# Where the Pool and Activation engines wait in the "apart" B-row pipeline of the Mamba scan loop

A Trainium2 kernel in raw Bass, reviewed for correctness before it was run.

## The reference

~~~python
import numpy as np
import jax
import jax.numpy as jnp
def _softmax(x, axis=-1):
    return jax.nn.softmax(x, axis=axis)
def _gelu(x):
    return jax.nn.gelu(x, approximate=True)
def _silu(x):
    return jax.nn.silu(x)
def _sigmoid(x):
    return jax.nn.sigmoid(x)
def _layernorm(x, axis=-1, eps=1e-05):
    m = jnp.mean(x, axis=axis, keepdims=True)
    v = jnp.var(x, axis=axis, keepdims=True)
    return (x - m) / jnp.sqrt(v + eps)
def _scatter_add(tgt, idx, src, axis=0):
    return tgt.at[idx].add(src)
def _segment_sum(src, seg, n):
    return jax.ops.segment_sum(src, seg, n)
kernel_name = 'mk_macaron_d1_jaxref_r8_10580e'
def setup_inputs(seed: int=0):
    np.random.seed(seed)
    _w = jnp.asarray
    def _L0_attn_setup():
        import jax, jax.numpy as jnp
        import numpy as np
        B, L, D, N, K = (2, 256, 128, 16, 4)
        LN_EPS = 1e-05
        def _mamba_block(x, W_in, W_conv, b_conv, W_xproj, W_dt, b_dt, A_log, ln_gamma, ln_beta, W_out, b_out):
            d = x.shape[-1]
            n = A_log.shape[-1]
            k = W_conv.shape[-1]
            x_res = x
            xz = x @ W_in.T
            x_in, z = (xz[..., :d], xz[..., d:])
            xc = jax.lax.conv_general_dilated(x_in.transpose(0, 2, 1), W_conv, window_strides=(1,), padding=[(k - 1, 0)], feature_group_count=d, dimension_numbers=('NCH', 'OIH', 'NCH')) + b_conv[None, :, None]
            x_conv = xc.transpose(0, 2, 1)
            gate = jax.nn.silu(x_conv) * z
            A = -jnp.exp(A_log)
            delta = jax.nn.softplus(gate @ W_dt.T + b_dt)
            BC = gate @ W_xproj.T
            B_p, C_p = (BC[..., :n], BC[..., n:])
            delta_A = jnp.exp(jnp.einsum('bld,dn->bldn', delta, A))
            delta_B_x = jnp.einsum('bld,bln,bld->bldn', delta, B_p, gate)
            def step(h, inp):
                a, bx = inp
                h = a * h + bx
                return (h, h)
            h0 = jnp.zeros((x.shape[0], d, n), x.dtype)
            _, hs = jax.lax.scan(step, h0, (delta_A.transpose(1, 0, 2, 3), delta_B_x.transpose(1, 0, 2, 3)))
            y = jnp.einsum('lbdn,bln->bld', hs, C_p)
            y = y + x_res
            mu = y.mean(-1, keepdims=True)
            var = ((y - mu) ** 2).mean(-1, keepdims=True)
            y = (y - mu) / jnp.sqrt(var + LN_EPS) * ln_gamma + ln_beta
            return y @ W_out.T + b_out
        key = jax.random.key(seed)
        ks = jax.random.split(key, 8)
        def w(k, shape, sc=0.02):
            return jax.random.normal(k, shape, dtype=jnp.float32) * sc
        x = jax.random.normal(ks[0], (B, L, D), dtype=jnp.float32)
        W_in = w(ks[1], (2 * D, D))
        W_conv = w(ks[2], (D, 1, K))
        b_conv = jnp.zeros((D,), jnp.float32)
        W_xproj = w(ks[3], (2 * N, D))
        W_dt = w(ks[4], (D, D))
        b_dt = jnp.zeros((D,), jnp.float32)
        A_log = jnp.log(jnp.tile(jnp.arange(1, N + 1, dtype=jnp.float32), (D, 1)))
        ln_gamma = jnp.ones((D,), jnp.float32)
        ln_beta = jnp.zeros((D,), jnp.float32)
        W_out = w(ks[5], (D, D))
        b_out = jnp.zeros((D,), jnp.float32)
        return dict(x=x, W_in=W_in, W_conv=W_conv, b_conv=b_conv, W_xproj=W_xproj, W_dt=W_dt, b_dt=b_dt, A_log=A_log, ln_gamma=ln_gamma, ln_beta=ln_beta, W_out=W_out, b_out=b_out)
    _L0_attn_in = _L0_attn_setup()
    def _L0_ffn_setup():
        import jax, jax.numpy as jnp
        import numpy as np
        H = 128
        F = 512
        E = 8
        TOP_K = 2
        B, S = (1, 256)
        key = jax.random.key(seed)
        k0, k1, k2, k3 = jax.random.split(key, 4)
        hidden_states = jax.random.normal(k0, (B, S, H), dtype=jnp.float32)
        gate_w = jax.random.normal(k1, (E, H), dtype=jnp.float32) * 0.02
        gate_up_w = jax.random.normal(k2, (E, 2 * F, H), dtype=jnp.float32) * 0.02
        down_w = jax.random.normal(k3, (E, H, F), dtype=jnp.float32) * 0.02
        return {'hidden_states': hidden_states, 'gate_w': gate_w, 'gate_up_w': gate_up_w, 'down_w': down_w}
    _L0_ffn_in = _L0_ffn_setup()
    _d = {'L0_attn_x': _L0_attn_in['x'], 'L0_attn_W_in': _L0_attn_in['W_in'], 'L0_attn_W_conv': _L0_attn_in['W_conv'], 'L0_attn_b_conv': _L0_attn_in['b_conv'], 'L0_attn_W_xproj': _L0_attn_in['W_xproj'], 'L0_attn_W_dt': _L0_attn_in['W_dt'], 'L0_attn_b_dt': _L0_attn_in['b_dt'], 'L0_attn_A_log': _L0_attn_in['A_log'], 'L0_attn_ln_gamma': _L0_attn_in['ln_gamma'], 'L0_attn_ln_beta': _L0_attn_in['ln_beta'], 'L0_attn_W_out': _L0_attn_in['W_out'], 'L0_attn_b_out': _L0_attn_in['b_out'], 'L0_ffn_gate_w': _L0_ffn_in['gate_w'], 'L0_ffn_gate_up_w': _L0_ffn_in['gate_up_w'], 'L0_ffn_down_w': _L0_ffn_in['down_w']}
    _x0 = _d['L0_attn_x']
    _d['L0_attn_x'] = jax.random.normal(jax.random.fold_in(jax.random.key(seed), 1), (8, 256, 128), dtype=_x0.dtype)
    del _x0
    return _d
def reference(L0_attn_x, L0_attn_W_in, L0_attn_W_conv, L0_attn_b_conv, L0_attn_W_xproj, L0_attn_W_dt, L0_attn_b_dt, L0_attn_A_log, L0_attn_ln_gamma, L0_attn_ln_beta, L0_attn_W_out, L0_attn_b_out, L0_ffn_gate_w, L0_ffn_gate_up_w, L0_ffn_down_w):
    def _L0_attn_ref(x, W_in, W_conv, b_conv, W_xproj, W_dt, b_dt, A_log, ln_gamma, ln_beta, W_out, b_out):
        import jax, jax.numpy as jnp
        import numpy as np
        B, L, D, N, K = (2, 256, 128, 16, 4)
        LN_EPS = 1e-05
        def _mamba_block(x, W_in, W_conv, b_conv, W_xproj, W_dt, b_dt, A_log, ln_gamma, ln_beta, W_out, b_out):
            d = x.shape[-1]
            n = A_log.shape[-1]
            k = W_conv.shape[-1]
            x_res = x
            xz = x @ W_in.T
            x_in, z = (xz[..., :d], xz[..., d:])
            xc = jax.lax.conv_general_dilated(x_in.transpose(0, 2, 1), W_conv, window_strides=(1,), padding=[(k - 1, 0)], feature_group_count=d, dimension_numbers=('NCH', 'OIH', 'NCH')) + b_conv[None, :, None]
            x_conv = xc.transpose(0, 2, 1)
            gate = jax.nn.silu(x_conv) * z
            A = -jnp.exp(A_log)
            delta = jax.nn.softplus(gate @ W_dt.T + b_dt)
            BC = gate @ W_xproj.T
            B_p, C_p = (BC[..., :n], BC[..., n:])
            delta_A = jnp.exp(jnp.einsum('bld,dn->bldn', delta, A))
            delta_B_x = jnp.einsum('bld,bln,bld->bldn', delta, B_p, gate)
            def step(h, inp):
                a, bx = inp
                h = a * h + bx
                return (h, h)
            h0 = jnp.zeros((x.shape[0], d, n), x.dtype)
            _, hs = jax.lax.scan(step, h0, (delta_A.transpose(1, 0, 2, 3), delta_B_x.transpose(1, 0, 2, 3)))
            y = jnp.einsum('lbdn,bln->bld', hs, C_p)
            y = y + x_res
            mu = y.mean(-1, keepdims=True)
            var = ((y - mu) ** 2).mean(-1, keepdims=True)
            y = (y - mu) / jnp.sqrt(var + LN_EPS) * ln_gamma + ln_beta
            return y @ W_out.T + b_out
        return _mamba_block(x, W_in, W_conv, b_conv, W_xproj, W_dt, b_dt, A_log, ln_gamma, ln_beta, W_out, b_out)
    def _L0_ffn_ref(hidden_states, gate_w, gate_up_w, down_w):
        import jax, jax.numpy as jnp
        import numpy as np
        H = 128
        F = 512
        E = 8
        TOP_K = 2
        B, S = (1, 256)
        b, s, h = hidden_states.shape
        x = hidden_states.reshape(-1, h)
        router_logits = x @ gate_w.T
        probs = jax.nn.softmax(router_logits.astype(jnp.float32), axis=-1)
        topw, sel = jax.lax.top_k(probs, TOP_K)
        topw = topw / jnp.sum(topw, axis=-1, keepdims=True)
        topw = topw.astype(x.dtype)
        combine = jnp.sum(jax.nn.one_hot(sel, E, dtype=x.dtype) * topw[..., None], axis=1)
        gu = jnp.einsum('th,efh->etf', x, gate_up_w)
        gate, up = (gu[..., :F], gu[..., F:])
        hact = up * jax.nn.gelu(gate, approximate=False)
        expert_out = jnp.einsum('etf,ehf->eth', hact, down_w)
        out = jnp.einsum('eth,te->th', expert_out, combine)
        return out.reshape(b, s, h)
    x = L0_attn_x
    x = x + 0.5 * _L0_ffn_ref(_layernorm(x, axis=-1), L0_ffn_gate_w, L0_ffn_gate_up_w, L0_ffn_down_w)
    x = x + _L0_attn_ref(_layernorm(x, axis=-1), L0_attn_W_in, L0_attn_W_conv, L0_attn_b_conv, L0_attn_W_xproj, L0_attn_W_dt, L0_attn_b_dt, L0_attn_A_log, L0_attn_ln_gamma, L0_attn_ln_beta, L0_attn_W_out, L0_attn_b_out)
    x = x + 0.5 * _L0_ffn_ref(_layernorm(x, axis=-1), L0_ffn_gate_w, L0_ffn_gate_up_w, L0_ffn_down_w)
    return x
_drawn_inputs = setup_inputs
def setup_inputs(seed=0):
    import zlib
    import numpy as np
    out = dict(_drawn_inputs(seed))
    spreads = {'L0_attn_b_conv': (0.0, 0.8),
     'L0_attn_b_dt': (0.0, 0.8),
     'L0_attn_ln_gamma': (1.0, 0.2),
     'L0_attn_ln_beta': (0.0, 0.322),
     'L0_attn_b_out': (0.0, 0.1)}
    factors = {'L0_attn_W_in': 8.0,
     'L0_attn_W_conv': 8.0,
     'L0_attn_W_xproj': 8.0,
     'L0_attn_W_dt': 8.0,
     'L0_attn_A_log': 8.0,
     'L0_ffn_gate_w': 8.0,
     'L0_ffn_gate_up_w': 7.05,
     'L0_ffn_down_w': 7.071}
    for name, (base, spread) in spreads.items():
        noise = np.random.default_rng([zlib.crc32(name.encode()), seed]).standard_normal(out[name].shape)
        drawn = base * np.exp(spread * noise) if base else spread * noise
        out[name] = jnp.asarray(drawn.astype(out[name].dtype))
    for name, factor in factors.items():
        out[name] = (out[name] * factor).astype(out[name].dtype)
    return out
~~~

## The kernel before

This version passed the check below.

Parts that the change does not touch are left out, as marked.

~~~python
from contextlib import ExitStack
import concourse.bass as bass
from concourse import mybir
ALU = mybir.AluOpType
ACT = mybir.ActivationFunctionType
AX = mybir.AxisListType
F32 = mybir.dt.float32
F32R = mybir.dt.float32r
BF16 = mybir.dt.bfloat16
I32 = mybir.dt.int32
I16 = mybir.dt.int16
U32 = mybir.dt.uint32
P = 128
B, L, D = 8, 256, 128
T = B * L
DR = D + 2
C = T // P
GROUPS, GC = 4, C // 4
GT = GC * P
E, F, TOPK = 8, 512, 2
FC = F // P
J = TOPK * C
NT = (T * TOPK - E) // P + E
RING = 6
H_ROWS, ROWS_AHEAD = 3, 3
UNROLL = 6
HEAD, TAIL = 6, 3
LOOPS = (NT - TAIL - HEAD) // UNROLL
TURN_AHEAD, DOWN_AFTER = 2, 2
X_SLOTS, W_SLOTS, H_SLOTS = 3, 3, 3
assert TURN_AHEAD == 2 and DOWN_AFTER == 2 and TURN_AHEAD < TAIL and DOWN_AFTER <= HEAD
PUT_AFTER = RING + TURN_AHEAD + DOWN_AFTER
PER_SLOT = tuple(len(range(r, NT, RING)) for r in range(RING))
HALVES = slice(0, F // 2), slice(F // 2, F)
GU = 2 * F
WCOLS = GU + FC * D
N = 16
TAPS = 4
PAD = TAPS
BLEN = L + PAD
EPS = 1e-5
BC_PARTS = 3
BCR = BC_PARTS * 2 * N
IN_BANK, Z_BANK, DECAY_BANK = 2, 4, 4
DT_BANK, BC_BANK = 6, 7
Y_AFTER = 2
APART = 3, 8
PE_APART_AT, ACT_APART_AT, POOL_APART_AT = (9, 12), (10, 13), (14, 2)
PE_BC_AT, ACT_HI_AT, DVE_LO_AT, PE_DT_AT = 2, 5, 6, 5
ACT_ABS_AT, ACT_RELU_AT, ACT_EXP_AT, ACT_LN_AT = 7, 8, 10, 11
POOL_DELTA_AT, POOL_GATE_AT = 11, 12
Y_BANK = (0, 1, 3, 6)
OUT_BANK = (2, 0, 4, 5)
ONEHOT_BANK = 3
POOL_ADDS = 2
ROUTER_BANK = 7
ROWS_FROM, ROWS_STEPS = 4, 8
TURN_BANK = 0
LOGITS_BANK = 2
CENTRED_BANK = 6
FAR = -3e38
START_BANK = 7
PIECES = (((0, 0, 2), (0, 2, 4), (1, 0, 4), (2, 0, 4), (3, 0, 4)),
          ((0, 0, 2), (0, 2, 4), (1, 0, 4), (2, 0, 4), (3, 0, 2), (3, 2, 4)))
X_BANK, GATE_BANK, UP_BANK, RESULT_BANK = (0, 7), (1, 3), (2, 6), (4, 5)
SETUP_BANK = 3, 1, 7
SPARE_BANK = 6
PREFIX_BANK = 1
B_LAG, C_LAG = 5, 4
DOWN_PARTS = (None, 0, 4), (0, 4, 6), (2, 6, 8)
JQ = 2
K_IDENT, K_CENTRE, K_GATE = 0, P, 2 * P
K_FIRST = K_GATE + E
K_TRI = K_FIRST + 8
K_IOTA = K_TRI + P // 2
K_TILES = K_IOTA + P * JQ // 2
K_BLOCK = K_TILES + NT * JQ // 2
K_TILE = K_BLOCK + J // 2
K_P = K_TILE + NT
K_SEL = K_P + 1
K_ORDER = K_SEL + 2 * N
K_COLS = K_ORDER + E
V_BCONV, V_BDT, V_GAMMA, V_BETA, V_CONV = 0, 1, 2, 3, 4
V_ALOG = V_CONV + TAPS
V_COLS = V_ALOG + N
M_INX, M_INZ, M_DT, M_OUT, M_BOUT, M_BC = 0, D, 2 * D, 3 * D, 4 * D, 5 * D
M_COLS = M_BC + BCR
assert GU == 2 * FC * D
assert HEAD + LOOPS * UNROLL == NT - TAIL and UNROLL % RING == 0 and UNROLL % 6 == 0
def past(value):
    return not isinstance(value, int) or value > 0
def tile_steps(engine, step):
    for i in range(HEAD):
# ... lines 94 to 100 left out
def lags_of_step(i):
    if isinstance(i, int) and i < DOWN_AFTER:
        return ()
    if isinstance(i, int) and i == NT - 2:
        return 2, 1
    if isinstance(i, int) and i == NT - 1:
        return 1,
    return DOWN_AFTER,
def is_apart(q, n):
    return n in APART and not (isinstance(q, int) and q == 0)
def products(q, n):
    if isinstance(q, int) and q == 0:
        return n + 1
    return q * (N - len(APART)) + len(APART) + n + 1 - sum(a < n for a in APART)
# ... lines 115 to 118 left out
def within(t):
    return not isinstance(t, int) or t < NT
def macaron_block(nc, x_in, experts_in, consts_in, vectors_in, mats_in, out):
    with ExitStack() as ctx:
        def sb(name, shape, dt=F32):
            return ctx.enter_context(nc.sbuf_tensor(name, shape, dt))
        def sem(name):
            return ctx.enter_context(nc.semaphore(name))
        x_dram = [nc.dram_tensor(f"x_rows_{l}", (T, DR), F32).ap() for l in range(2)]
        y_dram = [nc.dram_tensor(f"expert_rows_{l}", (TOPK * T, D), F32).ap() for l in range(2)]
        ps = ctx.enter_context(nc.psum_tensor("ps", [P, 8, 512], F32))
# ... lines 130 to 196 left out
        JP = J // GROUPS
        PAIRS, PAIRS_G = J // JQ, JP // JQ
# ... lines 199 to 270 left out
        cb_added, decay_padded = sem("cb_added"), sem("decay_padded")
        delta_ready, dg_ready = sem("delta_ready"), sem("dg_ready")
        b_spread, c_spread, c_copied, decay_ready = sem("b_spread"), sem("c_spread"), sem("c_copied"), sem("decay_ready")
        bx_ready, h_ready, hc_ready, hc_summed = sem("bx_ready"), sem("h_ready"), sem("hc_ready"), sem("hc_summed")
        apart_made, apart_copied, apart_ready = sem("apart_made"), sem("apart_copied"), sem("apart_ready")
        yT_ready, y_turned, out_done = sem("yT_ready"), sem("y_turned"), sem("out_done")
        out_added, out_summed, sum_copied = sem("out_added"), sem("out_summed"), sem("sum_copied")
# ... lines 278 to 286 left out
        def y_bank(q):
            if isinstance(q, int):
                return ps[:, 7 - q % 2, :]
            return ps[:, bass.ds(q + 5, 1), :].rearrange("p o t -> p (o t)")
        def next_bank(q):
            if isinstance(q, int):
                return ps[:, 7 - (q + 1) % 2, :]
            return ps[:, bass.ds(q * -1 + 8, 1), :].rearrange("p o t -> p (o t)")
        def group_cols(q):
            return slice(q * GT, (q + 1) * GT) if isinstance(q, int) else bass.ds(q * GT, GT)
        def grp(g):
            return slice(g * GC, (g + 1) * GC)
# ... lines 299 to 304 left out
        def _(sp):
# ... lines 306 to 311 left out
            for l in range(2):
                rows = x_dram[l].rearrange("(p c) d -> p c d", p=P)
                y_rows = y_dram[l].rearrange("(p c k) d -> p c k d", k=TOPK, p=P)
                for g in range(GROUPS):
                    sp.wait_ge(row_rstd_ready, l * GROUPS + g + 1)
                    if l:
                        sp.wait_ge(row_mean_ready, 2)
                    if l and g >= POOL_ADDS:
                        sp.wait_ge(sum_copied, g - POOL_ADDS + 1)
                    sp.dma_start(rows[:, grp(g), :], x[:, grp(g), :]).then_inc(x_stored[g], 16)
                if l == 0:
                    for after, first, last in DOWN_PARTS:
                        if after is not None:
                            sp.wait_ge(gathered[after], 16)
                        sp.dma_start(w_down[:, first:last], experts_in[:, first:last, GU:WCOLS]).then_inc(down_loaded, 16)
                    sp.wait_ge(gathered[RING - 1], 16)
                    sp.dma_start(mats[:], mats_in).then_inc(mats_in_s, 16)
                    sp.dma_start(vectors[:], vectors_in).then_inc(vectors_in_s, 16)
                for r in range(RING):
                    sp.wait_ge(scattered[r], 16 * (l + 1) * PER_SLOT[r])
                for i, (g, a, b) in enumerate(PIECES[l]):
                    sp.dma_start(ybuf[g][:, a:b], y_rows[:, g * GC + a:g * GC + b]).then_inc(y_loaded[l][i], 16)
            for i, (g, a, b) in enumerate(PIECES[1]):
                sp.wait_ge(x_moved, len(PIECES[0]) + i + 1)
                sp.dma_start(out[:, g * GC + a:g * GC + b, :], xn[:, g * GC + a:g * GC + b, :]).then_inc(stored, 16)
            sp.wait_ge(stored, 16 * len(PIECES[1]))
        @block.gpsimd
        def _(pool):
            order = [0]
            def chain(ins):
                order[0] += 1
                ins.then_inc(pool_order, 1)
                pool.wait_ge(pool_order, order[0])
            pool.memset(ones_b[:], 1.0)
            pool.memset(ones_f[:], 1.0)
            pool.memset(picked[:, C, :], 0.0)
            pool.memset(neg_one[:], -1.0)
            pool.memset(centred_gate[:, E:E + 1], -1.0 / D)
            pool.memset(eps[:], EPS)
            pool.memset(xnT[:, :, 0:PAD], 0.0).then_inc(xnT_padded, 1)
            chain(pool.memset(neg_half[:], -0.5))
            def rsqrt(g):
                v = grp(g)
                pool.wait_ge(var_ready, GROUPS + g + 1)
                pool.tensor_tensor(rstd[:, v], var_e[:, v], neg_half[:, v], ALU.pow).then_inc(rstd_ready, 1)
            def first_row_rstd(g, groups):
                v = slice(g * GC, (g + groups) * GC)
                pool.wait_ge(var_ready, g + groups)
                pool.tensor_tensor(row_rstd[:, v], var_e[:, v], neg_half[:, v], ALU.pow).then_inc(row_rstd_ready, groups)
            def second_row_rstd(g):
                v = grp(g)
                pool.wait_ge(row_var_made, g + 1)
                pool.tensor_tensor(row_rstd[:, v], row_var_e[:, v], neg_half[:, v], ALU.pow).then_inc(row_rstd_ready, 1)
            def add_output(q):
                pool.wait_ge(out_scaled_s, q + 1)
                pool.tensor_tensor(rows_of(q), rows_of(q), out_scaled[:, q].rearrange("p (c d) -> p c d", c=GC),
                                   ALU.add).then_inc(out_added, 1)
            def ffn(l):
                t0 = l * NT
                def get(t):
                    r = t % RING
                    if t >= RING:
                        pool.wait_ge(rows_normal[r], l * PER_SLOT[r] + t // RING)
                    pool.indirect_dma_start(
                        out=xg[:, r, :], out_offset=None, in_=x_dram[l],
                        in_offset=bass.IndirectOffsetOnAxis(ap=get_i[:, t:t + 1].bitcast(U32), axis=0),
                        bounds_check=T - 1, oob_is_err=False).then_inc(gathered[r], 16)
                def put(t):
                    pool.wait_ge(y_ready, t0 + t + 1)
                    pool.indirect_dma_start(
                        out=y_dram[l], in_=ysb[:, t % RING, :], in_offset=None,
                        out_offset=bass.IndirectOffsetOnAxis(ap=put_i[:, t:t + 1].bitcast(U32), axis=0),
                        bounds_check=TOPK * T - 1, oob_is_err=False).then_inc(scattered[t % RING], 16)
                for g in range(GROUPS):
                    pool.wait_ge(x_stored[g], 16 * (l + 1))
                pool.wait_ge(index_ready, l + 1)
                for t in range(RING):
                    get(t)
                for t in range(RING, NT + PUT_AFTER):
                    if t < NT:
                        get(t)
                    if t >= PUT_AFTER:
                        put(t - PUT_AFTER)
            def mamba():
                for g in range(GROUPS):
                    rsqrt(g)
                pool.wait_ge(setup_copied, 3)
                pool.wait_ge(xn_ready, GROUPS)
                pool.tensor_tensor(x[:, :, 0:D], x[:, :, 0:D], spread(out_c[:], 1, [P, C, D]), ALU.add).then_inc(cb_added, 1)
                pool.wait_ge(cb_added, 1)
                def add_delta(q):
                    pool.tensor_tensor(delta[:, group_cols(q)], delta[:, group_cols(q)], soft, ALU.add
                                       ).then_inc(delta_ready, 1)
                def gate_delta(q):
                    pool.tensor_tensor(gate[:, group_cols(q)], gate[:, group_cols(q)], delta[:, group_cols(q)], ALU.mult
                                       ).then_inc(dg_ready, 1)
                def times_apart(q, i):
                    pool.wait_ge(apart_copied, q * 2 + (i - 1))
                    pool.tensor_tensor(bx_apart[:, i, :], b_apart[:, i, :], gate[:, group_cols(q)], ALU.mult
                                       ).then_inc(apart_ready, 1)
                def before(q, n):
                    if n == POOL_DELTA_AT:
                        pool.wait_ge(log_done, q + 2)
                    if n == POOL_GATE_AT:
                        pool.wait_ge(delta_ready, q + 2)
                def prepare(q, n):
                    if n == POOL_DELTA_AT:
                        add_delta(q + 1)
                    if n == POOL_GATE_AT:
                        gate_delta(q + 1)
                    if n == POOL_APART_AT[0]:
                        pool.wait_ge(dg_ready, q + 2)
                        times_apart(q + 1, 0)
                def step(k, n, ring_new):
                    pool.wait_ge(h_ready, k + 1)
                    pool.wait_ge(c_copied, k + 1)
                    if not ring_new:
                        pool.wait_ge(hc_summed, k - 3)
                    pool.tensor_tensor(hc[:, n % 4, :], hs[:, n % 4, :], c_row[:, n % 4, :],
                                       ALU.mult).then_inc(hc_ready, 1)
                for n in range(N):
                    before(0, n)
                    step(n, n, n < 4)
                    prepare(0, n)
                with pool.Fori(1, GROUPS - 1) as q:
                    for n in range(N):
                        before(q, n)
                        step(q * N + n, n, False)
                        if n == POOL_APART_AT[1]:
                            times_apart(q, 1)
                        prepare(q, n)
                for n in range(N):
                    step((GROUPS - 1) * N + n, n, False)
                    if n == POOL_APART_AT[1]:
                        times_apart(GROUPS - 1, 1)
            for g in range(0, GROUPS, 2):
                first_row_rstd(g, 2)
            ffn(0)
            mamba()
            for q in range(POOL_ADDS):
                add_output(q)
            for g in range(GROUPS):
                second_row_rstd(g)
            ffn(1)
        @block.scalar
        def _(act):
            def copy_turned(s, g):
                act.wait_ge(xn_turned, s * GROUPS + g + 1)
                nc.scalar.copy(batch_pair(g), ps[:, TURN_BANK + g % 2, :].rearrange("p (b t) -> p b t", b=2)
                               ).then_inc(xnT_ready, 1)
            order = [0]
            def y_rstd(q):
                act.wait_ge(yvar_ready, q + 1)
                nc.scalar.activation(log_y[:, grp(q)], var_y[:, grp(q)], ACT.Ln).then_inc(log_y_made, 1)
                act.wait_ge(log_y_made, q + 1)
                nc.scalar.activation(yrstd[:, grp(q)], log_y[:, grp(q)], ACT.Exp, scale=-0.5).then_inc(yrstd_ready, 1)
            def scale_output(q):
                act.wait_ge(yrstd_ready, q + 1)
                act.wait_ge(out_done, q + 1)
                for c in range(GC):
                    i = nc.scalar.activation(out_scaled[:, q, c * P:(c + 1) * P], ps[:, OUT_BANK[q], c * P:(c + 1) * P],
                                             ACT.Copy, scale=yrstd[:, q * GC + c:q * GC + c + 1])
                i.then_inc(out_scaled_s, 1)
            def copy_sum(q):
                act.wait_ge(out_summed, q - POOL_ADDS + 1)
                nc.scalar.copy(rows_of(q), ps[:, OUT_BANK[q], :].rearrange("p (c d) -> p c d", c=GC)).then_inc(sum_copied, 1)
            def square_rows(q):
                if q < POOL_ADDS:
                    act.wait_ge(out_added, q + 1)
                else:
                    act.wait_ge(out_summed, q - POOL_ADDS + 1)
                act.wait_ge(row_mean_ready, 1)
                for c in range(GC):
                    at = q * GC + c
                    rows = x[:, at, 0:D] if q < POOL_ADDS else ps[:, OUT_BANK[q], c * P:(c + 1) * P]
                    i = nc.scalar.activation(out_scaled[:, q, c * P:(c + 1) * P], rows, ACT.Square,
                                             bias=new_mean[:, at:at + 1], accum_out=row_var[:, at:at + 1])
                i.then_inc(row_squared, 1)
            def mean_square(q):
                act.wait_ge(row_squared, q + 1)
                nc.scalar.activation(row_var_e[:, grp(q)], row_var[:, grp(q)], ACT.Identity, bias=eps[:, 0:1], scale=1.0 / D
                                     ).then_inc(row_var_made, 1)
            def scale_experts(l, i):
                g, a, b = PIECES[l][i]
                act.wait_ge(y_loaded[l][i], 16)
                act.wait_ge(half_w_ready, l + 1)
                for c in range(a, b):
                    m = nc.scalar.activation(ybuf[g][:, c, 0, :], ybuf[g][:, c, 0, :], ACT.Copy,
                                             scale=half_w[:, 0, g * GC + c:g * GC + c + 1])
                m.then_inc(y_scaled, 1)
            def load_table(function, i):
                nc.scalar.activation(table_use[:, i:i + 1], consts[:, 0:1], function)
            def row_ids(l):
                act.wait_ge(in_tile_ready, l + 1)
                nc.scalar.activation(ids_rhs[:, 1], in_tile[:], ACT.Copy, scale=consts[:, K_P:K_P + 1]).then_inc(rows_ready, 1)
            def second_weight(l):
                act.wait_ge(ldiff_ready, l + 1)
                nc.scalar.activation(e2[:], ldiff[:], ACT.Exp).then_inc(e2_ready, 1)
            def ffn(l):
                t0 = l * NT
                def x_copy(t, slot):
                    act.wait_ge(x_turned, t0 + t + 1)
                    if past(t0 + t - X_SLOTS + 1):
                        act.wait_ge(up_done, t0 + t - X_SLOTS + 1)
                    nc.scalar.copy(xT[:, slot % X_SLOTS, :], ps[:, X_BANK[slot % 2], 0:P]).then_inc(xT_ready, 1)
                def read_expert(t, slot):
                    act.reg_load(act_expert[slot % UNROLL], weights_i[0:1, bass.ds(t, 1)])
                def gate_weights(t, slot):
                    at = act.snap(act_expert[slot % UNROLL], min_val=0, max_val=E - 1) * GU
                    if past(t0 + t - W_SLOTS + 1):
                        act.wait_ge(gate_done, t0 + t - W_SLOTS + 1)
                    act.wait_ge(w_loaded, 16 * E)
                    nc.scalar.copy(w_now[:, slot % W_SLOTS, 0:F], flat_gate_up[:, bass.ds(at, F)]).then_inc(w_gate_ready, 1)
                def act_gelu(t, slot):
                    act.wait_ge(gate_done, t0 + t + 1)
                    if past(t0 + t - 1):
                        act.wait_ge(hact_done, 2 * (t0 + t - 1))
                    for half in HALVES:
                        nc.scalar.activation(gelu[:, slot % 2, half], ps[:, GATE_BANK[slot % 2], half], ACT.Gelu
                                             ).then_inc(gelu_done, 1)
                def step(i, slot, rounds):
                    if within(i + TURN_AHEAD + 1):
                        read_expert(i + TURN_AHEAD + 1, slot + TURN_AHEAD + 1)
                    act_gelu(i, slot)
                    if within(i + TURN_AHEAD):
                        gate_weights(i + TURN_AHEAD, slot + TURN_AHEAD)
                        x_copy(i + TURN_AHEAD, slot + TURN_AHEAD)
                act.wait_ge(experts_ready, l + 1)
                for t in range(TURN_AHEAD + 1):
                    read_expert(t, t)
                for t in range(TURN_AHEAD):
                    gate_weights(t, t)
                x_copy(0, 0)
                load_table(ACT.Gelu, 2 + l)
                x_copy(1, 1)
                tile_steps(act, step)
            def mamba():
                def input_silu(q):
                    act.wait_ge(conv_done, q + 1)
                    if q >= 2:
                        act.wait_ge(gate_ready, q - 1)
                    nc.scalar.activation(silu[:, q % 2, :], ps[:, IN_BANK + q % 2, :], ACT.Silu,
                                         bias=vectors[:, V_BCONV:V_BCONV + 1]).then_inc(silu_done, 1)
                def bc_hi(q, bank):
                    nc.scalar.copy(bc[:, group_cols(q)], bank[0:BCR]).then_inc(bc_hi_done, 1)
                def dt_abs(q, bank):
                    nc.scalar.activation(soft, bank, ACT.Abs, bias=vectors[:, V_BDT:V_BDT + 1])
                def dt_positive(q, bank):
                    nc.scalar.activation(delta[:, group_cols(q)], bank, ACT.Relu, bias=vectors[:, V_BDT:V_BDT + 1]
                                         ).then_inc(dt_read, 1)
                def copy_apart(q, i, bank):
                    act.wait_ge(apart_made, q * 2 + (i - 1))
                    if not (isinstance(q, int) and q == 1):
                        act.wait_ge(apart_ready, q * 2 + (i - 3))
                    nc.scalar.copy(b_apart[:, i, :], bank).then_inc(apart_copied, 1)
                def soft_exp(q):
                    nc.scalar.activation(soft, soft, ACT.Exp, scale=-1.0).then_inc(exp_done, 1)
                def soft_log(q):
                    nc.scalar.activation(soft, soft, ACT.Ln, bias=1.0).then_inc(log_done, 1)
                def before(q, n):
                    if n == ACT_HI_AT:
                        act.wait_ge(bc_made, q + 2)
                    if n == ACT_ABS_AT:
                        act.wait_ge(dt_made, q + 2)
                        act.wait_ge(delta_ready, q + 1)
                    if n == ACT_EXP_AT:
                        act.wait_ge(dt_read, q + 2)
                    if n == ACT_LN_AT:
                        act.wait_ge(exp_done, q + 2)
                    if n == N - 1:
                        act.wait_ge(delta_ready, q + 2)
                def prepare(q, n):
                    if n == ACT_HI_AT:
                        bc_hi(q + 1, next_bank(q))
                    if n == ACT_ABS_AT:
                        dt_abs(q + 1, next_bank(q))
                    if n == ACT_RELU_AT:
                        dt_positive(q + 1, next_bank(q))
                    if n in ACT_APART_AT:
                        copy_apart(q + 1, ACT_APART_AT.index(n), next_bank(q))
                    if n == ACT_EXP_AT:
                        soft_exp(q + 1)
                    if n == ACT_LN_AT:
                        soft_log(q + 1)
                act.wait_ge(setup_mm, 1)
                nc.scalar.copy(conv_w[:].rearrange("p a b -> p (a b)"), ps[:, SETUP_BANK[0], :]).then_inc(setup_copied, 1)
                act.wait_ge(setup_mm, 2)
                nc.scalar.copy(out_w[:], ps[:, SETUP_BANK[1], 0:P]).then_inc(setup_copied, 1)
                act.wait_ge(router_mm, 1)
                nc.scalar.copy(turned_out[:], ps[:, SETUP_BANK[0], 0:2 * P]).then_inc(router_copied, 1)
                act.wait_ge(router_mm, 2)
                nc.scalar.copy(out_gate[:], ps[:, SETUP_BANK[1], 0:2 * (E + 1)]).then_inc(router_copied, 1)
                for i in range(4):
                    scale_experts(0, i)
                load_table(ACT.Silu, 0)
                copy_turned(1, 0)
                scale_experts(0, 4)
                copy_turned(1, 1)
                input_silu(0)
                input_silu(1)
                copy_turned(1, 2)
                act.wait_ge(bc_made, 1)
                bc_hi(0, ps[:, BC_BANK, :])
                act.wait_ge(dt_made, 1)
                dt_abs(0, ps[:, DT_BANK, :])
                dt_positive(0, ps[:, DT_BANK, :])
                copy_turned(1, 3)
                nc.scalar.preload_act_table_set("natural_log_exp_and_others")
                act.wait_ge(dt_read, 1)
                soft_exp(0)
                act.wait_ge(exp_done, 1)
                soft_log(0)
                input_silu(2)
                input_silu(3)
                nc.scalar.preload_act_table_set("natural_log_exp_and_others")
                def decay(q, n):
                    from_delta = delta[:, bass.ds(q * GT, GT)].rearrange("p (b t) -> p b t", b=2)[:, :, 1:L]
                    to = ps[:, DECAY_BANK + n % 2, :].rearrange("p (b t) -> p b t", b=2)[:, :, 1:L]
                    nc.scalar.activation(to, from_delta, ACT.Exp, scale=neg_a[:, n:n + 1]).then_inc(decay_ready, 1)
                def copy_c(k, n, first, ring_new):
                    act.wait_ge(c_spread, k + 1)
                    if not ring_new:
                        act.wait_ge(hc_ready, k - 3)
                    if not first:
                        act.wait_ge(h_ready, k)
                    nc.scalar.copy(c_row[:, n % 4, :], ps[:, 2 + n % 2, :]).then_inc(c_copied, 1)
                act.wait_ge(decay_padded, 1)
                act.wait_ge(delta_ready, 1)
                decay(0, 0)
                act.wait_ge(decay_padded, 2)
                for n in range(N):
                    before(0, n)
                    copy_c(n, n, n < 1, n < 4)
                    decay((n + 1) // N, (n + 1) % N)
                    prepare(0, n)
                with act.Fori(1, GROUPS - 1) as q:
                    for n in range(N):
                        before(q, n)
                        copy_c(q * N + n, n, False, False)
                        decay(q + (n + 1) // N, (n + 1) % N)
                        prepare(q, n)
                for n in range(N):
                    copy_c((GROUPS - 1) * N + n, n, False, False)
                    if n + 1 < N:
                        decay(GROUPS - 1, n + 1)
            act_expert = [act.alloc_register(f"act_expert_{r}") for r in range(UNROLL)]
            act.wait_ge(gate_centred, 1)
            nc.scalar.copy(centred_gate[:, 0:E], ps[:, CENTRED_BANK, 0:E]).then_inc(centred_copied, 1)
            for g in range(GROUPS):
                copy_turned(0, g)
            row_ids(0)
# ... lines 663 to 695 left out
        def _(pe):
# ... lines 697 to 746 left out
            def ffn(l):
# ... lines 748 to 792 left out
                def step(i, slot, rounds):
                    if within(i + 1):
                        read_expert(i + 1, slot + 1)
                    gate(i, slot)
                    if isinstance(i, int) and i == 0:
                        turn_x(1, 1, 0)
                    up(i, slot)
                    if within(i + TURN_AHEAD):
                        turn_x(i + TURN_AHEAD, slot + TURN_AHEAD, rounds(TURN_AHEAD))
                    if isinstance(i, int) and i == DOWN_AFTER:
                        pe.wait_ge(down_loaded, 16 * len(DOWN_PARTS))
                    for lag in lags_of_step(i):
# ... lines 805 to 807 left out
            def mamba():
# ... lines 809 to 854 left out
                def spread_b(q, n, first=False):
                    if not first:
                        pe.wait_ge(bx_ready, bank_before(q, n))
                    pe.matmul(ps[:, n % 2, :], sel_r[0:BCR, n:n + 1].to_broadcast([BCR, P]),
                              bc[0:BCR, bass.ds(q * GT, GT)], start=True, stop=True).then_inc(b_spread, 1)
                def spread_c(q, n, first=False):
                    if not first:
                        pe.wait_ge(c_copied, q * N + n - 1)
                    pe.matmul(ps[:, 2 + n % 2, :], sel_r[0:BCR, N + n:N + n + 1].to_broadcast([BCR, P]),
                              bc[0:BCR, bass.ds(q * GT, GT)], start=True, stop=True).then_inc(c_spread, 1)
                def spread_apart(q, i, bank):
                    if i == 0:
                        pe.wait_ge(dt_read, q + 1)
                    else:
                        pe.wait_ge(apart_copied, q * 2 - 1)
                    pe.matmul(bank, sel_r[0:BCR, APART[i]:APART[i] + 1].to_broadcast([BCR, P]), bc[0:BCR, group_cols(q)],
                              start=True, stop=True).then_inc(apart_made, 1)
                def spread_ahead(q, n):
                    if not is_apart(q + (n + B_LAG) // N, (n + B_LAG) % N):
                        spread_b(q + (n + B_LAG) // N, (n + B_LAG) % N)
                    spread_c(q + (n + C_LAG) // N, (n + C_LAG) % N)
                def sum_states(q, n, first):
                    k = q * N + n
                    pe.wait_ge(hc_ready, k + 1)
                    if n == 0 and not first:
                        pe.wait_ge(apart_copied, q * 2)
                        pe.wait_ge(h_ready, (q - 1) * N + Y_AFTER + 2)
                    pe.matmul(y_bank(q), ident, hc[:, n % 4, :], start=(n == 0), stop=(n == N - 1)
                              ).then_inc(hc_summed, 1)
                def prepare(q, n):
                    if n == PE_BC_AT:
                        if isinstance(q, int) and q == 0:
                            pe.wait_ge(dt_read, 1)
                        else:
# ... lines 889 to 895 left out
                    if n in PE_APART_AT:
                        spread_apart(q + 1, PE_APART_AT.index(n), next_bank(q))
                pe.wait_ge(bc_ready, 1)
                pe.wait_ge(silu_done, GROUPS)
# ... lines 900 to 937 left out
                for n in range(N):
# ... lines 939 to 957 left out
                    sum_states(GROUPS - 1, n, False)
                    if n + B_LAG < N and not is_apart(GROUPS - 1, n + B_LAG):
                        spread_b(GROUPS - 1, n + B_LAG)
                    if n + C_LAG < N:
# ... lines 962 to 1000 left out
        def _(dve):
# ... lines 1002 to 1006 left out
            def statistics(rows, g, ready_sem, var=var_e, mean=None):
# ... lines 1008 to 1012 left out
                chain(i)
                if mean is not None:
                    dve.tensor_tensor(mean[:, grp(g)], mv[:, grp(g), 0], neg_one[:, grp(g)], ALU.mult)
                dve.tensor_tensor(var[:, grp(g)], mv[:, grp(g), 1], eps[:, grp(g)], ALU.add).then_inc(ready_sem, 1)
# ... lines 1017 to 1024 left out
            def route(l):
# ... lines 1026 to 1049 left out
                chain(dve.tensor_tensor(prod[:], top[:], spread(slot[:], 1, [P, TOPK, C, E]), ALU.mult))
                with nc.allow_low_precision(reason="one term of the sum is not 0, and it is a whole number"):
                    chain(dve.tensor_reduce(slot_i[:].rearrange("p (k c) -> p k c", k=TOPK), prod[:], AX.X, ALU.add))
                dve.tensor_scalar(slot_row[:], slot_i[:], P - 1, None, ALU.bitwise_and)
# ... lines 1054 to 1162 left out
            def mamba():
# ... lines 1164 to 1194 left out
                dve.wait_ge(delta_ready, 1)
                dve.tensor_tensor(gate[:, 0:GT], gate[:, 0:GT], delta[:, 0:GT], ALU.mult).then_inc(dg_ready, 1)
                for bank in range(2):
                    gate_product(2 + bank)
# ... lines 1199 to 1205 left out
                def b_times_input(q, n, ring_new=False):
                    if is_apart(q, n):
                        return
                    dve.wait_ge(b_spread, products(q, n))
                    if not ring_new:
                        dve.wait_ge(h_ready, q * N + n - 3)
                    dve.tensor_tensor(bx[n % 4], ps[:, n % 2, :], gate[:, bass.ds(q * GT, GT)],
                                      ALU.mult).then_inc(bx_ready, 1)
                def scan(q, n, first):
                    k = q * N + n
                    i = APART.index(n) if is_apart(q, n) else None
                    if i is None:
                        dve.wait_ge(bx_ready, products(q, n))
                    else:
                        dve.wait_ge(apart_ready, q * 2 + (i - 1))
                    dve.wait_ge(decay_ready, k + 1)
                    if not first:
                        dve.wait_ge(hc_ready, k - 3)
                    dve.tensor_tensor_scan(hs[:, n % 4, :], ps[:, DECAY_BANK + n % 2, :],
                                           bx[n % 4] if i is None else bx_apart[:, i, :], 0.0,
                                           ALU.mult, ALU.add).then_inc(h_ready, 1)
                def prepare(q, n):
                    if n == DVE_LO_AT:
                        bc_lo(q + 1, next_bank(q))
                dve.wait_ge(dg_ready, 1)
                b_times_input(0, 0, True)
                for n in range(N):
                    if n == N - 1:
                        scan(0, n, False)
                        dve.wait_ge(dg_ready, 2)
                    b_times_input((n + 1) // N, (n + 1) % N, n + 1 < 4)
                    prepare(0, n)
                    if n < N - 1:
                        scan(0, n, n < 4)
                with dve.Fori(1, GROUPS - 1) as q:
                    for n in range(N):
                        if n == N - 1:
                            scan(q, n, False)
                            dve.wait_ge(dg_ready, q + 2)
                        b_times_input(q + (n + 1) // N, (n + 1) % N)
                        prepare(q, n)
# ... lines 1247 to 1299 left out
_INS = ["x_rows", "experts", "consts", "vectors", "mats"]
# ... lines 1301 to 1319 left out
def kernel(**inputs):
# ... lines 1321 to 1338 left out
    args = [nc.dram_tensor(f"in_{k}", arrays[k].shape, mybir.dt.from_np(arrays[k].dtype), kind="ExternalInput").ap()
            for k in _INS]
    args.append(nc.dram_tensor("out_rows", (P, C, D), F32, kind="ExternalOutput").ap())
# ... lines 1342 to 1345 left out
~~~

## The change

The change gathers the semaphore waits of the apart path (state rows 3 and 8, whose B product is made on Pool from a copy by the scalar engine) into the `before` hooks, beside the other waits of a step. `copy_apart` and `times_apart` then become bare instructions. Thresholds are rewritten from the prepared group `q + 1` to the current group `q`, and the last group on Pool gets its own explicit wait. Each step thus does its waiting up front and runs its instructions back to back.

~~~diff
--- before.py
+++ after.py
@@ -405,23 +405,26 @@
                 def gate_delta(q):
                     pool.tensor_tensor(gate[:, group_cols(q)], gate[:, group_cols(q)], delta[:, group_cols(q)], ALU.mult
                                        ).then_inc(dg_ready, 1)
                 def times_apart(q, i):
-                    pool.wait_ge(apart_copied, q * 2 + (i - 1))
                     pool.tensor_tensor(bx_apart[:, i, :], b_apart[:, i, :], gate[:, group_cols(q)], ALU.mult
                                        ).then_inc(apart_ready, 1)
                 def before(q, n):
                     if n == POOL_DELTA_AT:
                         pool.wait_ge(log_done, q + 2)
                     if n == POOL_GATE_AT:
                         pool.wait_ge(delta_ready, q + 2)
+                    if n == POOL_APART_AT[0]:
+                        pool.wait_ge(dg_ready, q + 2)
+                        pool.wait_ge(apart_copied, q * 2 + 1)
+                    if n == POOL_APART_AT[1] and not (isinstance(q, int) and q == 0):
+                        pool.wait_ge(apart_copied, q * 2)
                 def prepare(q, n):
                     if n == POOL_DELTA_AT:
                         add_delta(q + 1)
                     if n == POOL_GATE_AT:
                         gate_delta(q + 1)
                     if n == POOL_APART_AT[0]:
-                        pool.wait_ge(dg_ready, q + 2)
                         times_apart(q + 1, 0)
                 def step(k, n, ring_new):
                     pool.wait_ge(h_ready, k + 1)
                     pool.wait_ge(c_copied, k + 1)
@@ -440,8 +443,10 @@
                         if n == POOL_APART_AT[1]:
                             times_apart(q, 1)
                         prepare(q, n)
                 for n in range(N):
+                    if n == POOL_APART_AT[1]:
+                        pool.wait_ge(apart_copied, (GROUPS - 1) * 2)
                     step((GROUPS - 1) * N + n, n, False)
                     if n == POOL_APART_AT[1]:
                         times_apart(GROUPS - 1, 1)
             for g in range(0, GROUPS, 2):
@@ -559,11 +564,8 @@
                 def dt_positive(q, bank):
                     nc.scalar.activation(delta[:, group_cols(q)], bank, ACT.Relu, bias=vectors[:, V_BDT:V_BDT + 1]
                                          ).then_inc(dt_read, 1)
                 def copy_apart(q, i, bank):
-                    act.wait_ge(apart_made, q * 2 + (i - 1))
-                    if not (isinstance(q, int) and q == 1):
-                        act.wait_ge(apart_ready, q * 2 + (i - 3))
                     nc.scalar.copy(b_apart[:, i, :], bank).then_inc(apart_copied, 1)
                 def soft_exp(q):
                     nc.scalar.activation(soft, soft, ACT.Exp, scale=-1.0).then_inc(exp_done, 1)
                 def soft_log(q):
@@ -573,8 +575,13 @@
                         act.wait_ge(bc_made, q + 2)
                     if n == ACT_ABS_AT:
                         act.wait_ge(dt_made, q + 2)
                         act.wait_ge(delta_ready, q + 1)
+                    if n in ACT_APART_AT:
+                        i = ACT_APART_AT.index(n)
+                        act.wait_ge(apart_made, q * 2 + (i + 1))
+                        if not (isinstance(q, int) and q == 0):
+                            act.wait_ge(apart_ready, q * 2 + (i - 1))
                     if n == ACT_EXP_AT:
                         act.wait_ge(dt_read, q + 2)
                     if n == ACT_LN_AT:
                         act.wait_ge(exp_done, q + 2)
~~~

## The check

The check is the build for the chip, then a run in the instruction-level simulator with its race detector on. The run must end, and the outputs must be finite and agree with the reference within bounds. The ways it can end:

A. it passes
B. a data race: two accesses to the same memory (SBUF, PSUM or DRAM) that nothing orders, a PSUM bank conflict among them
C. a semaphore race: a wait that different increments can meet, or an increment or clear that is not ordered with a wait and can change what the wait sees
D. deadlock or hang: instructions wait on each other for ever, whether the build finds the cycle, the simulator stops, or the run times out
E. NaN or inf turns up in an output or on the way
F. wrong values: finite, but they differ from the reference by more than the check allows
G. a read of memory that was never written or still holds another tile's data, or an access out of bounds
H. the build refuses the kernel: no space, an operand or instruction that the hardware rules do not allow, or a check of the builder such as low-precision accumulation
I. the chip stops the program with an error

## The review, before the run

**Thresholds.**
- `copy_apart(q + 1, i)` used to wait for `apart_made` at 2(q+1)+i-1. The new `apart_made, q * 2 + (i + 1)` is the same number.
- `apart_ready` was 2(q+1)+i-3 and is now `q * 2 + (i - 1)`, also equal. The exemption moves correctly from prepared group 1 to current group 0.
- On Pool, `apart_copied` is 2q+1 for part 0 and 2q for part 1, as before. The last group waits for 6, and three groups of two copies give 6.
- Group 0 has no part 1 to multiply and is exempt at n = 2.

**Data hazards.** Every wait moves earlier on the same engine, so no ordering is lost. `b_apart`, `bx_apart` and the PSUM bank from `next_bank(q)` keep their producers and consumers in order. Shapes, dtypes and numerics do not change. A new data race, uninitialised read or wrong value has no source here.

**Pool liveness.**
- At n = 14, `dg_ready >= q + 2` comes from Pool's own `gate_delta` at n = 12, earlier in its program.
- `apart_copied >= 2q + 1` comes from scalar step 10, which needs `hc_ready` only up to `k - 3`. Pool reaches that long before step 14.
- At n = 2, the wait for 2q refers to scalar step 13 of the previous group.
- None of these closes a cycle by itself.

**Scalar-engine liveness; least trusted.** The wait on `apart_made` now stands before `copy_c` and `decay` of steps 10 and 13. Previously it stood after them. The tensor engine supplies `apart_made`, but it also waits on `copy_c`:
- `spread_ahead(q, n)` calls `spread_c` for n + `C_LAG` = n + 4.
- `spread_c` does `pe.wait_ge(c_copied, q * N + n - 1)`, because C uses only two PSUM banks (`2 + n % 2`).
- So PE step n needs `copy_c` of n + 2.

With q = 0:
- PE step 8 runs `spread_c(0, 12)`, which waits for `c_copied >= 11`, meaning `copy_c(10)` has finished.
- `spread_apart(1, 0)`, the first increment of `apart_made`, is in `prepare(0, 9)`. That is one PE step later in an in-order stream.
- After step 9 the scalar engine has brought `c_copied` to 10. Step 10 now begins with `act.wait_ge(apart_made, 1)`, and `copy_c(10)` is behind it.

PE waits for `c_copied` 11 and the scalar engine waits for `apart_made` 1. Neither can move. Pool stops at step 10 on `c_copied >= 11`. DVE stops at scan 11, since `decay(11)` also belongs to scalar step 10.

The old order was only just live: `copy_c(10)` ran first, PE step 8 was released, and `prepare(0, 9)` then served the wait. Part 1 has the same shape. PE step 11 needs `copy_c(13)`, `spread_apart(1, 1)` is at PE step 12, and scalar step 13 now waits before `copy_c(13)`.

**The PE loop body is not shown.** Could `prepare(q, 9)` come before `spread_ahead(q, 8)`?
- The visible last-group loop issues `sum_states(n)` and then the spreads for n + 5 and n + 4, so the earlier groups must use the same indices.
- The existing wait for `dt_made` before `copy_c(7)`, with `PE_DT_AT = 5`, implies that `prepare(n)` precedes `spread_ahead(n)` within a step. Otherwise `spread_c(9)` would need `copy_c(7)` and the old version would already hang.
- Even that favourable order leaves `spread_ahead(8)` ahead of `prepare(9)`.
- Waits in `before` need a gap of at least two steps between PE and the scalar engine. B/C has 2 to 5 and delta has 5 to 7, but apart has only 9 to 10 and 12 to 13.

Only an unusual hidden order on PE would rescue it.

Chances: A 5%, B 1%, C 1%, D 91%, E 0.5%, F 0.5%, G 0.5%, H 0.5%, I 0%.
Forecast: D

## The result

The version deadlocked.

~~~text
DeadlockException: Deadlock detected!
simulate(): machine quiescent with 40 timeline(s) still parked — deadlock:
  core 0 I-1555: parked on SemWait { wait: SyncWait { sync_type: semaphore, id: 209, ant_name: Some("apart_made"), wait_mode: sem_ge_imm, wait_value: Some(1), wait_reg: None }, receive_overhead_ns: 4 }
  core 0 I-3468: parked on DeviceAcquire { device: Engine { engine: PE, component: WAIT_STAGE }, role: OTHER, parts: DeviceParts { mask: 65535, mode: 0 } }
  core 0 I-3468: parked on SemWait { wait: SyncWait { sync_type: semaphore, id: 203, ant_name: Some("c_copied"), wait_mode: sem_ge_imm, wait_value: Some(11), wait_reg: None }, receive_overhead_ns: 29 }
  core 0 I-3470: parked on DeviceAcquire { device: Engine { engine: PE, component: WAIT_STAGE }, role: OTHER, parts: DeviceParts { mask: 65535, mode: 0 } }
  core 0 I-3472: parked on DeviceAcquire { device: Engine { engine: PE, component: WAIT_STAGE }, role: OTHER, parts: DeviceParts { mask: 65535, mode: 0 } }
  core 0 I-3474: parked on DeviceAcquire { device: Engine { engine: PE, component: WAIT_STAGE }, role: OTHER, parts: DeviceParts { mask: 65535, mode: 0 } }
  core 0 I-3476: parked on DeviceAcquire { device: Engine { engine: PE, component: WAIT_STAGE }, role: OTHER, parts: DeviceParts { mask: 65535, mode: 0 } }
  core 0 I-3478: parked on DeviceAcquire { device: Engine { engine: PE, component: WAIT_STAGE }, role: OTHER, parts: DeviceParts { mask: 65535, mode: 0 } }
  core 0 I-3480: parked on DeviceAcquire { device: Engine { engine: PE, component: WAIT_STAGE }, role: OTHER, parts: DeviceParts { mask: 65535, mode: 0 } }
  core 0 I-3482: parked on DeviceAcquire { device: Engine { engine: PE, component: WAIT_STAGE }, role: OTHER, parts: DeviceParts { mask: 65535, mode: 0 } }
  core 0 I-3494: parked on DeviceAcquire { device: Engine { engine: PE, component: ISSUE_QUEUE }, role: OTHER, parts: DeviceParts { mask: 65535, mode: 0 } }
  core 0 I-508: parked on SemWait { wait: SyncWait { sync_type: semaphore, id: 203, ant_name: Some("c_copied"), wait_mode: sem_ge_imm, wait_va
~~~

## The repair

A later version passed the same check. Against the failing version:

~~~diff
--- before.py
+++ after.py
@@ -39,19 +39,19 @@
 PAD = TAPS
 BLEN = L + PAD
 EPS = 1e-5
 BC_PARTS = 3
 BCR = BC_PARTS * 2 * N
 IN_BANK, Z_BANK, DECAY_BANK = 2, 4, 4
 DT_BANK, BC_BANK = 6, 7
 Y_AFTER = 2
 APART = 3, 8
-PE_APART_AT, ACT_APART_AT, POOL_APART_AT = (9, 12), (10, 13), (14, 2)
+PE_APART_AT, ACT_APART_AT, POOL_APART_AT = (7, 10), (11, 14), (14, 2)
 PE_BC_AT, ACT_HI_AT, DVE_LO_AT, PE_DT_AT = 2, 5, 6, 5
 ACT_ABS_AT, ACT_RELU_AT, ACT_EXP_AT, ACT_LN_AT = 7, 8, 10, 11
 POOL_DELTA_AT, POOL_GATE_AT = 11, 12
 Y_BANK = (0, 1, 3, 6)
 OUT_BANK = (2, 0, 4, 5)
 ONEHOT_BANK = 3
 POOL_ADDS = 2
 ROUTER_BANK = 7
 ROWS_FROM, ROWS_STEPS = 4, 8
~~~

## Why

The fault is the new block in the scalar engine's `before`, `act.wait_ge(apart_made, q * 2 + (i + 1))` under `if n in ACT_APART_AT:`. Its threshold equals the old one. Only its place changed: it stood inside `copy_apart`, after `copy_c` and `decay` of the step, and now stands before them.

**Code order, group 0.**
- Scalar engine, step 10: `before(0, 10)` waits for `apart_made` 1. Behind it come `copy_c(10)`, which gives the eleventh `c_copied`, then `decay(0, 11)`, then `prepare`.
- PE: `spread_ahead(0, 8)` issues `spread_c(0, 12)`, because `C_LAG` is 4. Its wait is `pe.wait_ge(c_copied, q * N + n - 1)`, which is 11. Behind it, in `prepare(0, 9)`, is `spread_apart(1, 0)`, which gives the first `apart_made`.

**Who waits for whom.** The scalar engine has done `copy_c(0)` to `copy_c(9)`, so `c_copied` is 10 when it parks on `apart_made` 1. PE parks on `c_copied` 11. Each increment lies behind the other engine's wait.

The message shows both ends. I-1555 waits for `apart_made` 1, the value of the new wait at q = 0, i = 0. I-3468 waits for `c_copied` 11 and is also listed at the PE `WAIT_STAGE`. On PE, 11 = 0 * 16 + 12 - 1 makes it `spread_c(0, 12)`. I-508 waits on `c_copied` too, but its value is cut off. Pool's step 10 would wait there for 11.

**Why the earlier version ran.** Step 10 did `copy_c(10)` first and waited afterwards. PE passed step 8 and reached `prepare(0, 9)`. The scalar engine's wait then stood ahead of `copy_c(11)`, while `spread_ahead(0, 9)` needs `c_copied` 12. Since that version passed, PE must issue `prepare(0, 9)` before `spread_ahead(0, 9)`; that loop body is not printed.

**Part 1 has the same shape.** `spread_ahead(0, 11)` needs `c_copied` 14, which is `copy_c(13)`. `spread_apart(1, 1)` was at PE step 12 and the new wait is ahead of `copy_c(13)`. This run stopped before reaching it.

**The repair.** The one changed line sets PE to (7, 10) and the scalar engine to (11, 14), a gap of four steps instead of one.
- Part 0: at the start of step 11 the scalar engine has made 11 `c_copied`. PE needs at most 10 to get through step 7, whichever order that step has. So `apart_made` 1 comes.
- `spread_apart(1, 0)` also waits for `dt_read` 2, from scalar step 8. To get through that step the scalar engine needs `spread_c(8)`, which PE issues at step 4, and `dt_made` 2, which by `PE_DT_AT` comes from PE step 5, so the earlier place closes no new cycle.
- Part 1: `spread_apart(1, 1)` at PE step 10 needs `apart_copied` 1, from scalar step 11, and at most 13 `c_copied`. The scalar engine has 14 when it waits at step 14.

This cures the cycle: the producer now comes before any PE wait that needs the parked engine. It does not hide it from the check.

The moved waits remain in the passing version, so waiting at the start of a step is not wrong in itself. The moved Pool waits, the last group's explicit wait and the `apart_ready` wait are unchanged too and have no part in the cycle. `POOL_APART_AT` keeps its values.

**Not settled.** By the same counts, moving only PE to (7, 10), or only the scalar engine to (11, 14), would break this cycle. The second relies on the inferred order within PE's step. Neither was run. The left-out PE lines for group 0 are inferred from `spread_ahead`, from the last group and from the reported value 11.

## On a chip

It would hang a chip too, though no chip run is shown: both waits are ordinary semaphore waits in the instruction streams. The Trainium skill's page "Debugging Trainium Hangs" lists an unsatisfiable set of semaphore waits as a cause of kernel hangs, and its page "TensorE: Matmul & The Clock Gate" says that matmuls stay in program order, so PE could not bring `spread_apart` forward.

## The review in hindsight

The review was right in letter and cause. The deciding step was to compare places in the streams after finding the thresholds equal: "PE step 8 runs `spread_c(0, 12)`, which waits for `c_copied >= 11`" against "`copy_c(10)` is behind it". The message shows those two waits with those two values, 1 and 11.

It also did not stop at "Every wait moves earlier on the same engine, so no ordering is lost". It used that only for data hazards and judged liveness separately.

The unprinted PE loop was handled soundly. The review inferred from the `dt_made` wait that `prepare(n)` comes before `spread_ahead(n)`, then noted that even this order leaves `spread_ahead(8)` ahead of `prepare(9)`. The old `apart_made` wait gives the same inference for step 9: had `spread_ahead(0, 9)` come first, the version before would have hung.

Its rule that such waits need a gap of at least two steps agrees with the repair, which widens the gap to four. No real flaw shows.

## What to carry to other kernels

When a wait is hoisted to the start of a step, an equal threshold and a stricter order say nothing about liveness. List what the engine would have signalled between the new place and the old one, and check whether the producer of the awaited count needs any of those signals first. In a software pipeline, turn the lags into counts: here PE ran four C rows ahead over two banks, so its step n needed the scalar engine's step n + 2, and a producer only one step before its consumer was too close once the consumer waited at the start of its step.
